# A change to a kernel

A Trainium2 kernel in raw Bass. Each change is traced through the code before it is run; then its result is given, and at the end why.

## The inputs

From the reference program:

~~~python
kernel_name = 'mk_decoder_preln_d1_seqx_r8_14fb7f'
~~~

The reference program's inputs, by name, type and shape:

~~~text
x: float32 [8, 128, 256]
ctx_2048: float32 [8, 128, 256]
mask_Bx1x2048_fk1: float32 [8, 1, 256]
L0_attn_w_qkv: float32 [768, 256]
L0_attn_w_out: float32 [256, 256]
L0_attn_w_c1: float32 [64, 256]
L0_attn_w_c2: float32 [1, 64]
L0_xattn_Wq: float32 [128, 128]
L0_xattn_bq: float32 [128]
L0_xattn_Wk: float32 [128, 128]
L0_xattn_bk: float32 [128]
L0_xattn_Wv: float32 [128, 128]
L0_xattn_bv: float32 [128]
L0_ffn_expert_bias: float32 [8]
L0_ffn_gate_w: float32 [8, 256]
L0_ffn_w1: float32 [8, 128, 256]
L0_ffn_w2: float32 [8, 256, 128]
L0_ffn_w3: float32 [8, 128, 256]
L0_ffn_sw1: float32 [128, 256]
L0_ffn_sw2: float32 [256, 128]
L0_ffn_sw3: float32 [128, 256]
~~~

## The kernel

This version passes the check below. Parts that the changes do not touch are left out, as marked.

~~~python
from contextlib import ExitStack
import concourse.bass as bass
from concourse import mybir
import numpy as np
F32 = mybir.dt.float32
BF16 = mybir.dt.bfloat16
ALU = mybir.AluOpType
ACT = mybir.ActivationFunctionType
AX = mybir.AxisListType
P = 128
B, D = 8, 256
PAIRS = B // 2
H = 16
HD1, HD2 = D // H, P // H
E = 8
KT = D // P
WINDOW = 64
NEG = 1.0e6
MASKED = -1.0e30
EPS = 1e-5
SLOTS = 6
HOLDS = ((slice(0, 3), slice(3, 5)),
         (slice(1, 6, 2), slice(2, 5, 2)))
LOW = (5, 0)
UPPER = (slice(0, 5), slice(1, 6))
MASK_ROW, MASK_ROWS = SLOTS * HD2, 12
MAX_ROW = 96
A_ROWS, B_ROWS = MAX_ROW, MAX_ROW + 3
A0, A1, B0, B1, PV, F0, F1 = 0, 1, 2, 3, 4, 6, 7
BOTH, FIRST, SECOND = slice(0, 2), slice(0, 1), slice(1, 2)
TURN0, TURN1 = PAIRS - 1, PAIRS
def columns(batches):
    return slice(P * batches.start, P * batches.stop)
class Banks:
    def __init__(self, up, gates, down):
        self.up, self.gates, self.down = up, gates, down
def banks_of(batches):
    if batches == FIRST:
        return Banks((A0, A1), B0, F1)
    if batches == SECOND:
        return Banks((B1, PV), PV + 1, F0)
    return Banks((PV, B1), PV + 1, F1)
SELF_BANKS = (F0, A1, B0, B1)
A_BANKS = ((A0, A1, B0, B1), (A0, A1))
NORM_AT = 5
SECOND_AT = 2
ORDER = (E,) + tuple(range(E))
def wait(engine, sem, count):
    if not (isinstance(count, int) and count == 0):
        engine.wait_ge(sem, count)
class Chain:
    def __init__(self, engine, sem, links):
        self.engine, self.sem, self.links = engine, sem, links
    def start(self, turn):
        self.base, self.n = turn * self.links, 0
    def link(self, instruction):
        instruction.then_inc(self.sem, 1)
        self.n += 1
        self.engine.wait_ge(self.sem, self.base + self.n)
    def end(self):
        assert self.n == self.links, self.n
def decoder(nc, x, ctx_in, mask, wqkv, wout, wq, wk, wv, bq, bk, bv, ebias, gate, w13, w2,
            cos, sin, keep_qk, keep_kq, ident, lower, out):
    with ExitStack() as stack:
        def sb(name, shape, dt=F32):
            return stack.enter_context(nc.sbuf_tensor(name, shape, dt))
        def sem(name):
            return stack.enter_context(nc.semaphore(name))
        ps = stack.enter_context(nc.psum_tensor("ps", [P, 8, 512], F32))
# ... lines 70 to 82 left out
        id_f = sb("id_f", [P, P])
# ... lines 84 to 128 left out
        o2s = sb("o2s", [P, 2, D])
        ez = sb("ez", [P, 2, E])
        den = sb("den", [P, 2, E])
        score = sb("score", [P, 2, E])
        biased = sb("biased", [P, 2, E])
        above = sb("above", [P, 2, E, E])
        equal = sb("equal", [P, 2, E, E])
        rank = sb("rank", [P, 2, E])
        gates = sb("gates", [P, 2, E])
        g_bc = sb("g_bc", [P, E, D])
        mrow_q = g_bc[0:B, 0:6, :].bitcast(BF16).rearrange("b e (u t) -> b (e u) t", u=2)
        mrow_k = prob[0:B, 4:7, :].bitcast(BF16).rearrange("b e (u t) -> b (e u) t", u=4)
        u13 = sb("u13", [P, 2, 2, D])
        m_all, m_pen, m_r = u13[0:B, 0, 0], u13[0:B, 0, 1], u13[0:B, 1]
        tanh_u = sb("tanh_u", [P, 2, D])
        u_times_u3 = sb("u_times_u3", [P, 2, D])
        hT = sb("hT", [P, 2, D])
        d_stack1 = nc.dram_tensor("d_stack1", [2, SLOTS, P, 2, D], BF16).ap()
        d_stack2 = nc.dram_tensor("d_stack2", [2, SLOTS, P, 2, D], BF16).ap()
        d_o1 = nc.dram_tensor("d_o1", [H, 32, D], F32).ap()
        d_o2 = nc.dram_tensor("d_o2", [2, H, 32, D], F32).ap()
        d_mrow = nc.dram_tensor("d_mrow", [2, B, MASK_ROWS, D], BF16).ap()
        ld_ident = sem("ld_ident")
        ld_qkv = [sem(f"ld_qkv{n}") for n in range(3)]
        ld_tables = sem("ld_tables")
        ld_keep = sem("ld_keep")
        ld_rest = sem("ld_rest")
        x_ld = sem("x_ld")
        ctx_ld = sem("ctx_ld")
# ... lines 158 to 229 left out
        ln3_chain = sem("ln3_chain")
        xn3_ready = sem("xn3_ready")
        xT3_ps = sem("xT3_ps")
        xT3_sb = sem("xT3_sb")
        logits = sem("logits")
        ez_ready = sem("ez_ready")
        route_chain = sem("route_chain")
        gates_ready = sem("gates_ready")
        g_ps = sem("g_ps")
        g_sb = sem("g_sb")
        up = sem("up")
        u_ready = sem("u_ready")
        th_ready = sem("th_ready")
        wu_ready = sem("wu_ready")
        h_ready = sem("h_ready")
        down = sem("down")
        x3_ready = sem("x3_ready")
        out_st = sem("out_st")
        block = stack.enter_context(nc.Block())
        N_STACK1, N_STACK2 = 16 * 8, 16 * 6
        REST = 12
        def self_parts(engine, isa, j):
            engine.wait_ge(high1, j + 1)
            engine.wait_ge(rope_done, 2 * j + 2)
            isa.tensor_tensor(qk1[:], qk1[:], parts1[:, 0], ALU.subtract).then_inc(rest1_ready, 1)
            engine.wait_ge(mid1, j + 1)
            engine.wait_ge(rest1_ready, j + 1)
            isa.tensor_tensor(parts1[:, 2], qk1[:], parts1[:, 1], ALU.subtract).then_inc(parts1_ready, 1)
        @block.sync
        def _(sp):
            def load_x(j):
                sp.dma_start(x_in[:], x[bass.ds(2 * j, 2)].rearrange("a s d -> s a d")).then_inc(x_ld, 16)
            def load_ctx(i):
                sp.dma_start(ctx_sb[:], ctx_in[bass.ds(2 * i, 2)].rearrange("a s d -> s a d")).then_inc(ctx_ld, 16)
            def load_masks(i):
                sp.dma_start(m_bc[:], mask[bass.ds(2 * i, 2)].rearrange("a o t -> o a t").broadcast_to([P, 2, D])
                             ).then_inc(mbc_ld, 16)
                for a in range(2):
                    sp.dma_start(m_col[:, a, :], mask[bass.ds(2 * i + a, 1)].rearrange("a o (k p) -> p (a o k)", p=P),
                                 allow_slow_non_contiguous=True).then_inc(mbc_ld, 16)
            def self_part(j, c):
                sp.wait_ge((high1, mid1)[c], j + 1)
                for n in range(2):
                    slots = HOLDS[n][c]
                    k = len(range(*slots.indices(SLOTS)))
                    sp.dma_start(d_stack1[n, slots].rearrange("c p t s -> p c (t s)"),
                                 parts1[:, c, n:n + 1, :].broadcast_to([P, k, 2 * D])).then_inc(parts1_st, 16)
            def self_stacks(j):
                sp.wait_ge(parts1_ready, j + 1)
# ... lines 279 to 290 left out
            def self_max(j):
                sp.wait_ge(mT1_sb, j + 1)
                sp.dma_start(stack1[0][MAX_ROW:B_ROWS], mT1[:]).then_inc(mrow1_ld, 16)
            def self_out_store(j, a):
                sp.wait_ge(o1_sb, 2 * j + a + 1)
                sp.dma_start(d_o1[:, :, P * a:P * (a + 1)].rearrange("(g q) r s -> (q r) g s", q=4),
                             o1[:, :, P * a:P * (a + 1)]).then_inc(o1_st[a], 16)
            def self_out_load(j, a):
                cols = slice(P * a, P * (a + 1))
                sp.wait_ge(o1_st[a], 16 * (j + 1))
                for k in range(KT):
                    half = d_o1[8 * k:8 * k + 8, :, cols]
                    sp.dma_start(o1d[:, k, cols], half[:, 0:HD1, :]).then_inc(o1_ld[a], 16)
                    sp.dma_start(o1s[:, k, cols], half[:, HD1:2 * HD1, :]).then_inc(o1_ld[a], 16)
            def self_out(j):
                for a in range(2):
                    self_out_store(j, a)
                for a in range(2):
                    self_out_load(j, a)
            def cross_stacks(i):
                for c, done in enumerate((high2, mid2)):
                    sp.wait_ge(done, i + 1)
                    for n in range(2):
                        slots = HOLDS[n][c]
                        k = len(range(*slots.indices(SLOTS)))
                        sp.dma_start(d_stack2[n, slots].rearrange("c p a t -> p c (a t)"),
                                     parts2[:, c, n:n + 1].rearrange("p n a t -> p n (a t)")
                                     .broadcast_to([P, k, 2 * D])).then_inc(parts2_st, 16)
                sp.wait_ge(parts2_ready, i + 1)
                for a in range(2):
# ... lines 321 to 329 left out
            def cross_mask_rows(i):
                for a in range(2):
                    for n in range(2):
                        rows = d_mrow[n, bass.ds(2 * i + a, 1)].rearrange("a r (o t) -> (a r) o t", o=1)
                        sp.dma_start(stack2[a][n][MASK_ROW:MASK_ROW + MASK_ROWS],
                                     rows.broadcast_to([MASK_ROWS, H, D])).then_inc(stack2_ld[a], 16)
            def cross_max(i, a):
                sp.wait_ge(mT2_sb, 2 * i + a + 1)
                sp.dma_start(stack2[a][0][MAX_ROW:B_ROWS], mT2[:, a, :]).then_inc(mrow2_ld[a], 16)
            def cross_out(i, a):
                sp.wait_ge(o2_sb, 2 * i + a + 1)
                sp.dma_start(d_o2[a].rearrange("(g q) r t -> (q r) g t", q=4), o2[:]).then_inc(o2_st, 16)
                sp.wait_ge(o2_st, 16 * (2 * i + a + 1))
                sp.dma_start(o2d[:, a, :], d_o2[a, :, 0:HD2, :]).then_inc(o2_ld[a], 16)
                sp.dma_start(o2s[:, a, :], d_o2[a, :, HD2:2 * HD2, :]).then_inc(o2_ld[a], 16)
            def body(i, has_self, has_experts):
                if has_self:
                    sp.wait_ge(x1_ready, i + 1)
                    load_x(i + 1)
                wait(sp, exp2, 32 * i)
                cross_mask_rows(i)
                cross_stacks(i)
                if has_self:
                    sp.wait_ge(ctx_proj, i + 1)
                    load_ctx(i + 1)
                if has_experts:
                    store(i - 1)
                if has_self:
                    self_part(i + 1, 0)
                cross_max(i, 0)
                if has_self:
                    self_part(i + 1, 1)
                    self_stacks(i + 1)
                cross_max(i, 1)
                cross_out(i, 0)
                if has_self:
                    self_max(i + 1)
                cross_out(i, 1)
                if has_self:
                    self_out(i + 1)
                if has_self:
                    sp.wait_ge(x2_ready, 2 * i + 2)
                    load_masks(i + 1)
            def store(i):
                sp.wait_ge(x3_ready, i + 1)
                sp.dma_start(out[bass.ds(2 * i, 2)].rearrange("a s d -> s a d"), x2[:]).then_inc(out_st, 16)
            def store_batch(turn, a):
                sp.wait_ge(x3_ready, turn + 1)
                sp.dma_start(out[2 * (PAIRS - 1) + a], x2[:, a, :]).then_inc(out_st, 16)
            load_x(0)
            sp.dma_start(id_f[:], ident).then_inc(ld_ident, 16)
            for n in range(3):
                cols = slice(D * n, D * (n + 1))
# ... lines 383 to 394 left out
            sp.dma_start(d_mrow[1], mrow_k).then_inc(mrow_st, 16)
            self_max(0)
            self_out(0)
            sp.wait_ge(mrow_st, 32)
            sp.wait_ge(fills2, 8)
            body(0, True, False)
            with sp.Fori(1, PAIRS - 1) as i:
                body(i, True, True)
            body(PAIRS - 1, False, True)
            store_batch(TURN0, 0)
            store_batch(TURN1, 1)
            sp.wait_ge(out_st, 16 * (PAIRS + 1))
        @block.tensor
        def _(pe):
            def self_turn(j):
                pe.wait_ge(xn1_ready, j + 1)
                wait(pe, x1_ready, j)
                for k in range(KT):
                    for a in range(2):
                        mm = pe.transpose(ps[:, F0, D * k + P * a:D * k + P * (a + 1)],
                                          xn1[:, a, P * k:P * (k + 1)], id_f[:])
                mm.then_inc(xT1_ps, 1)
            def self_project(j, n):
# ... lines 418 to 426 left out
            def self_project_v(j):
                pe.wait_ge(rope_read, 2 * j + 1)
                if isinstance(j, int) and j == 0:
                    pe.wait_ge(ld_qkv[2], 16)
                for a in range(2):
                    for k in range(KT):
                        mm = pe.matmul(ps[:, F1, D * a:D * (a + 1)], xn1T[:, k, P * a:P * (a + 1)],
                                       wqkv_sb[:, k, 2 * D:3 * D], start=(k == 0), stop=(k == KT - 1))
                mm.then_inc(proj1, 1)
# ... lines 436 to 454 left out
            def self_turn_max(j):
                pe.wait_ge(mparts1_ready, j + 1)
                mT = ps[:, F0, :].bitcast(BF16)
                for a in range(2):
                    mm = pe.transpose(mT[:, P * a:P * (a + 1)], mparts1[:, a], id_b[:])
                mm.then_inc(mT1_ps, 1)
# ... lines 461 to 476 left out
            def self_values(j, c):
                a, g = c // 4, c % 4
                pe.wait_ge(exp1, 8 * j + c + 1)
                if c == 4:
                    pe.wait_ge(o1_sb, 2 * j + 1)
                for n in range(4):
                    mm = pe.matmul(ps[32 * n:32 * n + 32, F1, P * g:P * (g + 1)], v1[:, a, 4 * g + n, :],
                                   prob[:, c, P * n:P * (n + 1)], start=True, stop=True)
                mm.then_inc(values1, 1)
            def self_step(j, c):
                if c < 8:
                    self_exp_scores(j, c)
                if c > 0:
                    self_values(j, c - 1)
            def self_project_out(j, a):
                pe.wait_ge(attn_ready, 2 * j + a + 1)
                for k in range(KT):
                    mm = pe.matmul(ps[:, F0, D * a:D * (a + 1)], attnT[:, k, P * a:P * (a + 1)],
                                   wout_sb[:, k, :], start=(k == 0), stop=(k == KT - 1))
                mm.then_inc(oproj, 1)
# ... lines 497 to 506 left out
            def cross_project(i):
                pe.wait_ge(xn2_ready, i + 1)
                for a in range(2):
                    mm = pe.matmul(ps[:, A0 + a, 0:D], wx_sb[:, 0, :], xn2[:, a, :], start=True, stop=True)
                mm.then_inc(q2_proj, 1)
            def cross_max_scores(i, a, chunks):
                for c in chunks:
# ... lines 514 to 520 left out
                    elif a == 1:
                        pe.wait_ge(max2_done, 32 * i + 16 + c - 1 if c >= 2 else 32 * i + 13 + c)
                    for n in range(2):
                        h = 2 * (c % 8) + n
# ... lines 525 to 528 left out
            def cross_turn_max(i, a):
                pe.wait_ge(mparts2_ready, 2 * i + a + 1)
                if a == 0:
                    wait(pe, o2_sb, 2 * i)
                mT = ps[:, (PV, A0)[a], :].bitcast(BF16)
                for t in range(2):
                    mm = pe.transpose(mT[:, P * t:P * (t + 1)], mparts2[:, a, t], id_b[:])
                mm.then_inc(mT2_ps, 1)
# ... lines 537 to 564 left out
            def cross_half(i, scores, values, t):
                if scores is not None:
                    cross_exp_scores(i, scores[0], 4 * scores[1] + 2 * t)
                if values is not None:
                    cross_values(i, *values, t)
            def experts_prepare(i, batches=BOTH, has_self=False):
                bank, rows = banks_of(batches), range(batches.start, batches.stop)
                pe.wait_ge(xn3_ready, i + 1)
                for k in range(KT):
                    for a in rows:
                        mm = pe.transpose(ps[:, bank.up[0], D * k + P * a:D * k + P * (a + 1)],
                                          xn3[:, a, P * k:P * (k + 1)], id_f[:])
                mm.then_inc(xT3_ps, 1)
                pe.wait_ge(xT3_sb, i + 1)
                if has_self:
                    pe.wait_ge(o1_sb, 2 * i + 4)
                for a in rows:
                    for k in range(KT):
                        mm = pe.matmul(ps[:, bank.down, E * a:E * (a + 1)], xn3T[:, k, P * a:P * (a + 1)],
                                       gate_sb[:, k, :], start=(k == 0), stop=(k == KT - 1))
                mm.then_inc(logits, 1)
            def expert_up(i, n, batches=BOTH):
                e, u, cols = ORDER[n], 9 * i + n, columns(batches)
                if n > 1:
                    pe.wait_ge(u_ready, u - 1)
                for w in range(2):
                    for k in range(KT):
                        mm = pe.matmul(ps[:, banks_of(batches).up[n % 2], D * w + cols.start:D * w + cols.stop],
                                       w13_sb[:, e, k, w, :], xn3T[:, k, cols], start=(k == 0), stop=(k == KT - 1))
                mm.then_inc(up, 1)
            def experts_gates(i, q, batches=BOTH):
                if q == 0:
                    pe.wait_ge(gates_ready, i + 1)
                else:
                    pe.wait_ge(g_sb, 4 * i + q)
                for n in range(2):
                    for a in range(batches.start, batches.stop):
                        e = 2 * q + n
                        mm = pe.matmul(ps[:, banks_of(batches).gates, D * n + P * a:D * n + P * (a + 1)],
                                       gates[:, a, e:e + 1].broadcast_to([P, P]), id_f[:], start=True, stop=True)
                mm.then_inc(g_ps, 1)
            def expert_down(i, n, batches=BOTH):
                e = ORDER[n]
                pe.wait_ge(h_ready, 9 * i + n + 1)
                for a in range(batches.start, batches.stop):
                    mm = pe.matmul(ps[:, banks_of(batches).down, D * a:D * (a + 1)], hT[:, n % 2, P * a:P * (a + 1)],
                                   w2_sb[:, e, :], start=(n == 0 and a == batches.start), stop=(n == E),
                                   skip_group_check=True)
                mm.then_inc(down, 1)
            def experts_first(i, batches=BOTH):
                expert_up(i, 0, batches)
                experts_gates(i, 0, batches)
                expert_up(i, 1, batches)
            def experts_rest(i, batches=BOTH, has_self=False):
                expert_up(i, 2, batches)
                for n in range(E + 1):
                    if n < 3:
                        experts_gates(i, n + 1, batches)
                    if n + 3 <= E:
                        expert_up(i, n + 3, batches)
                    expert_down(i, n, batches)
                    if n == 7 and has_self:
                        self_turn(i + 2)
                    if n == 6 and batches == FIRST:
                        experts_prepare(TURN1, SECOND)
            def body(i, has_self, has_experts):
                j = i + 1
                cross_project(i)
                if has_experts:
                    experts_rest(i - 1, has_self=has_self)
                elif has_self:
                    self_turn(j)
                for step in range(3):
                    if has_experts:
                        cross_max_scores(i, 0, range(4 * step, 4 * step + 4))
                    if step == 0 and has_experts:
                        pe.wait_ge(x3_ready, i)
                    if has_self:
                        if step < 2:
                            self_project(j, step)
                        else:
                            self_project_v(j)
                cross_max_scores(i, 0, range(12 if has_experts else 0, 16))
                cross_max_scores(i, 1, range(2))
                cross_turn_max(i, 0)
                cross_max_scores(i, 1, range(2, 8))
                for t in range(2):
                    cross_half(i, (0, 0), None, t)
                    cross_max_scores(i, 1, range(8 + 2 * t, 10 + 2 * t))
                for t in range(2):
                    cross_half(i, (0, 1), (0, 0), t)
                    cross_max_scores(i, 1, range(12 + 2 * t, 14 + 2 * t))
                cross_half(i, (0, 2), (0, 1), 0)
                cross_turn_max(i, 1)
                cross_half(i, (0, 2), (0, 1), 1)
                if has_self:
                    self_max_scores(j, range(1))
                for n, (scores, values) in enumerate((((0, 3), (0, 2)), ((1, 0), (0, 3)), ((1, 1), None))):
                    for t in range(2):
                        cross_half(i, scores, values, t)
                        if has_self:
                            self_max_scores(j, range(2 * n + t + 1, 2 * n + t + 2))
                cross_half(i, None, (1, 0), 0)
                if has_self:
                    self_max_scores(j, range(7, 8))
                cross_half(i, None, (1, 0), 1)
                for g in (2, 3):
                    for t in range(2):
                        cross_half(i, (1, g), (1, g - 1), t)
                        if has_self and (g, t) == (2, 0):
                            self_turn_max(j)
                for t in range(2):
                    cross_half(i, None, (1, 3), t)
                if has_self:
                    for c in range(9):
                        self_step(j, c)
                    cross_project_context(j)
                    experts_prepare(i, has_self=True)
                    for a in range(2):
                        self_project_out(j, a)
                    experts_first(i)
# ... lines 686 to 710 left out
        def _(act):
            def self_tokens(j):
                act.wait_ge(xT1_ps, j + 1)
                act.copy(xn1T[:].rearrange("p k s -> p (k s)"), ps[:, F0, :]).then_inc(xT1_sb, 1)
            def self_split(j):
                act.wait_ge(rope_done, 2 * j + 2)
                act.copy(parts1[:, 0], qk1[:]).then_inc(high1, 1)
                act.wait_ge(proj1, 3 * j + 3)
                if isinstance(j, int) and j == 0:
                    act.wait_ge(fills1, 3)
                act.copy(v1[:, :, :, 0:HD1], ps[:, F1, :].rearrange("p (a h d) -> p a h d", a=2, h=H)
                         ).then_inc(v1_ready, 1)
                act.wait_ge(rest1_ready, j + 1)
                act.copy(parts1[:, 1], qk1[:]).then_inc(mid1, 1)
            def self_turn_max(j):
                act.wait_ge(mT1_ps, j + 1)
                act.copy(mT1[:], ps[0:3 * H, F0, :].bitcast(BF16)[:, 0:D]).then_inc(mT1_sb, 1)
            def self_exponential(j, c):
                act.wait_ge(scores_b1, 8 * j + c + 1)
                if c == 0:
                    if isinstance(j, int) and j == 0:
                        act.wait_ge(mrow_st, 32)
                    else:
                        act.wait_ge(values2, 8 * j)
                act.activation(prob[:, c, :], ps[:, SELF_BANKS[c % 4], :], ACT.Exp,
                               scale=float(HD1) ** -0.5).then_inc(exp1, 1)
            def self_out(j, a):
                act.wait_ge(values1, 8 * j + 4 * a + 4)
                wait(act, o1_st[a], 16 * j)
                act.copy(o1[:, :, P * a:P * (a + 1)], ps[:, F1, :].rearrange("p (g s) -> p g s", g=4)
                         ).then_inc(o1_sb, 1)
            def turn_max(i, a):
                act.wait_ge(mT2_ps, 2 * i + a + 1)
                act.copy(mT2[:, a, :], ps[0:3 * H, (PV, A0)[a], :].bitcast(BF16)[:, 0:D]).then_inc(mT2_sb, 1)
            def exponentials(i, a, heads):
                for h in heads:
                    u = 16 * a + h
                    act.wait_ge(scores_b2, 32 * i + u + 1)
                    if u < 8:
                        wait(act, values2, 8 * i)
                    elif h % 4 == 0:
                        act.wait_ge(values2, 8 * i + u // 4 - 1)
                    act.activation(prob[:, h % 8, :], ps[:, B0 + h % 2, :], ACT.Exp).then_inc(exp2, 1)
            def cross_out(i, a):
                act.wait_ge(values2, 8 * i + 4 * a + 4)
                wait(act, o2_st, 16 * (2 * i + a))
                act.copy(o2[:].rearrange("p g s -> p (g s)"), ps[:, PV:PV + 2, :].rearrange("p b n -> p (b n)")
                         ).then_inc(o2_sb, 1)
            def cross_high(i):
                act.wait_ge(qk2_done, 2 * i + 2)
                for a in range(2):
                    ins = act.copy(parts2[:, 0, :, a], qk2[:, a])
                ins.then_inc(high2, 1)
            def cross_mid(i):
                act.wait_ge(rest2_ready, i + 1)
                for a in range(2):
                    ins = act.copy(parts2[:, 1, :, a], qk2[:, a])
                ins.then_inc(mid2, 1)
            def experts_tokens(i, batches=BOTH):
                cols = columns(batches)
                act.wait_ge(xT3_ps, i + 1)
                act.copy(xn3T[:, :, cols],
                         ps[:, banks_of(batches).up[0], :].rearrange("p (k s) -> p k s", k=KT)[:, :, cols]
                         ).then_inc(xT3_sb, 1)
            def experts_logits(i, batches=BOTH):
                act.wait_ge(logits, i + 1)
                act.activation(ez[:, batches, :].rearrange("p a e -> p (a e)"),
                               ps[:, banks_of(batches).down, E * batches.start:E * batches.stop], ACT.Exp, scale=-1.0
                               ).then_inc(ez_ready, 1)
            def tanh_up(i, n, batches=BOTH):
                cols = columns(batches)
                act.wait_ge(u_ready, 9 * i + n + 1)
                if n >= 2 or batches == SECOND:
                    act.wait_ge(h_ready, 9 * i + n - 1)
                act.activation(tanh_u[:, n % 2, cols], u13[:, n % 2, 0, cols], ACT.Tanh, scale=0.5).then_inc(th_ready, 1)
            def experts_gates(i, q, batches=BOTH):
                cols = columns(batches)
                act.wait_ge(g_ps, 4 * i + q + 1)
                act.copy(g_bc[:, 2 * q:2 * q + 2, cols],
                         ps[:, banks_of(batches).gates, :].rearrange("p (e t) -> p e t", e=2)[:, :, cols]
                         ).then_inc(g_sb, 1)
            def experts_rest(i, first, batches=BOTH):
                for n in range(first, E + 1):
                    tanh_up(i, n, batches)
                    if 0 < n < 3:
                        experts_gates(i, n + 1, batches)
                    if n == 7 and batches == FIRST:
                        experts_tokens(TURN1, SECOND)
            def residual_base(i):
                act.wait_ge(x1_ready, i + 1)
                wait(act, out_st, 16 * i)
                act.copy(x2[:], x1[:]).then_inc(x2_based, 1)
            def body(i, has_self, has_experts):
                j, f = i + 1, i - 1
                if has_experts:
                    experts_gates(f, 1)
                cross_high(i)
                if has_experts:
                    tanh_up(f, 1)
                    experts_gates(f, 2)
                cross_mid(i)
                if has_experts:
                    experts_rest(f, 2)
                if has_self:
                    self_tokens(j)
                    self_split(j)
                turn_max(i, 0)
                residual_base(i)
                exponentials(i, 0, range(10))
                turn_max(i, 1)
                exponentials(i, 0, range(10, 16))
                exponentials(i, 1, range(4))
                cross_out(i, 0)
                exponentials(i, 1, range(4, 10))
                if has_self:
                    self_turn_max(j)
                exponentials(i, 1, range(10, 16))
                cross_out(i, 1)
                if has_self:
                    for c in range(8):
                        self_exponential(j, c)
                        if c == 4:
                            self_out(j, 0)
                    self_out(j, 1)
                    experts_tokens(i)
                    experts_logits(i)
                    experts_gates(i, 0)
                    tanh_up(i, 0)
            act.dma_start(cos_sb[:], cos).then_inc(ld_tables, 16)
            act.dma_start(sin_sb[:], sin).then_inc(ld_tables, 16)
            act.dma_start(keep_f[:, 0, :], keep_qk).then_inc(ld_keep, 16)
            act.dma_start(keep_f[:, 1, :], keep_kq).then_inc(ld_keep, 16)
            act.dma_start(m_all[:], mask.rearrange("b o t -> b (o t)")).then_inc(mall_ld, 16)
            self_tokens(0)
            for n, w in enumerate((wq, wk, wv)):
                act.dma_start(wx_sb[:, n, :], w).then_inc(ld_rest, 16)
            act.dma_start(bqk_sb[:, 0:1], bq).then_inc(ld_rest, 16)
            act.dma_start(bqk_sb[:, 1:2], bk).then_inc(ld_rest, 16)
            act.dma_start(bv_sb[:], bv.broadcast_to([P, P])).then_inc(ld_rest, 16)
            act.dma_start(ebias_sb[:], ebias.broadcast_to([P, E])).then_inc(ld_rest, 16)
            act.dma_start(gate_sb[:], gate.rearrange("(k p) n -> p k n", p=P)).then_inc(ld_rest, 16)
            act.dma_start(lower_sb[:].rearrange("p e f -> p (e f)"), lower.broadcast_to([P, E * E])).then_inc(ld_rest, 16)
            self_split(0)
            self_turn_max(0)
# ... lines 855 to 857 left out
                    self_out(0, 0)
            self_out(0, 1)
            body(0, True, False)
            with act.Fori(1, PAIRS - 1) as i:
                body(i, True, True)
            body(PAIRS - 1, False, True)
            experts_tokens(TURN0, FIRST)
            for turn, batches in ((TURN0, FIRST), (TURN1, SECOND)):
                experts_logits(turn, batches)
                experts_gates(turn, 0, batches)
                tanh_up(turn, 0, batches)
                experts_gates(turn, 1, batches)
                experts_rest(turn, 1, batches)
        @block.gpsimd
        def _(pool):
            nc.gpsimd.memset(minus_half[:], -0.5).then_inc(small_fills, 1)
            def inverse_deviation(which, turn):
                pool.wait_ge(var_ready[which], turn + 1)
                nc.gpsimd.tensor_tensor(rstd[:], var_eps[:], minus_half[:], ALU.pow).then_inc(rstd_ready[which], 1)
            def self_sine(j):
                for n in range(2):
                    pool.wait_ge(rope_read, 2 * j + n + 1)
                    part = swapped[:, n, :].rearrange("p (g s) -> p g s", g=4)
                    nc.gpsimd.tensor_tensor(part, part, sin_sb[:].rearrange("p (o s) -> p o s", o=1)
                                            .broadcast_to([P, 4, P]), ALU.mult).then_inc(sin_done, 1)
            def cross_mask_values(i):
                pool.wait_ge(v2t_ready, i + 1)
                pool.wait_ge(mbc_ld, 48 * (i + 1))
                wait(pool, values2, 8 * i)
                for n in range(4):
                    keep = m_col[:, n // 2, n % 2:n % 2 + 1].rearrange("p (o u) -> p o u", o=1)
                    ins = nc.gpsimd.tensor_tensor(v2[:, n, :, 0:HD2], v2t[:, n, :].rearrange("p (h d) -> p h d", h=H),
                                                  keep.broadcast_to([P, H, HD2]), ALU.mult)
                ins.then_inc(v2_ready, 1)
            def expert_product(i, n, batches=BOTH):
                u, cols = 9 * i + n, columns(batches)
                pool.wait_ge(u_ready, u + 1)
                if n >= 2 or batches == SECOND:
                    pool.wait_ge(h_ready, u - 1)
                nc.gpsimd.tensor_tensor(u_times_u3[:, n % 2, cols], u13[:, n % 2, 0, cols], u13[:, n % 2, 1, cols], ALU.mult
                                        ).then_inc(wu_ready, 1)
            def body(i, has_self, has_experts):
                j, f = i + 1, i - 1
                inverse_deviation(1, i)
                if has_experts:
                    expert_product(f, 0)
                    expert_product(f, 1)
                cross_mask_values(i)
                if has_experts:
                    for n in range(2, NORM_AT + 1):
                        expert_product(f, n)
                if has_self:
                    inverse_deviation(0, j)
                if has_experts:
                    for n in range(NORM_AT + 1, E + 1):
                        expert_product(f, n)
                if has_self:
                    self_sine(j)
                    self_parts(pool, nc.gpsimd, j)
                inverse_deviation(2, i)
# ... lines 918 to 946 left out
        def _(dve):
            v = nc.vector
            ln = [Chain(dve, s, 2) for s in (ln1_chain, ln2_chain, ln3_chain)]
            def layer_norm(which, turn, src, xn, ready, batches=BOTH):
                chain = ln[which]
                chain.start(turn)
# ... lines 953 to 959 left out
                v.tensor_scalar(var_eps[:, batches], moments[:, batches, 1:2], EPS, None, ALU.add).then_inc(var_ready[which], 1)
                dve.wait_ge(rstd_ready[which], turn + 1)
                for a in range(batches.start, batches.stop):
                    ins = v.tensor_scalar(xn[:, a, :], src[:, a, :], moments[:, a, 0:1], rstd[:, a, :],
# ... lines 964 to 991 left out
            mp2 = Chain(dve, mp2_chain, 3)
            def max_parts(chain, turn, top, rest, parts, ready):
                parts = parts[:, :, 0:3 * H].rearrange("p t (c h) -> p t c h", c=3)
                chain.start(turn)
                chain.link(v.tensor_scalar(parts[:, :, 0, :], top, -1.0, None, ALU.mult))
                chain.link(v.scalar_tensor_tensor(rest, top, -1.0, parts[:, :, 0, :], ALU.mult, ALU.subtract))
                chain.link(v.tensor_copy(parts[:, :, 1, :], rest))
                v.tensor_tensor(parts[:, :, 2, :], rest, parts[:, :, 1, :], ALU.subtract).then_inc(ready, 1)
                chain.end()
            def self_norm(j):
                dve.wait_ge(x_ld, 16 * (j + 1))
                wait(dve, xT1_ps, j)
                layer_norm(0, j, x_in, xn1, xn1_ready)
            def self_rope(j, n):
                dve.wait_ge(proj1, 3 * j + n + 1)
                v.tensor_tensor(qk1[:, n, :].rearrange("p (g s) -> p g s", g=4),
                                ps[:, (F1, F0)[n], :].rearrange("p (g s) -> p g s", g=4),
                                cos_sb[:].rearrange("p (o s) -> p o s", o=1).broadcast_to([P, 4, P]), ALU.mult)
                v.stream_shuffle(swapped[:, n, :], ps[:, (F1, F0)[n], :], [lane ^ H for lane in range(32)]
                                 ).then_inc(rope_read, 1)
            def self_rope_sum(j, n):
                dve.wait_ge(rope_read, 2 * j + n + 1)
                dve.wait_ge(sin_done, 2 * j + n + 1)
                v.tensor_tensor(qk1[:, n, :], qk1[:, n, :], swapped[:, n, :], ALU.add).then_inc(rope_done, 1)
            def self_max(j):
                for c in range(8):
                    a, h0 = c // 4, 4 * (c % 4)
                    dve.wait_ge(scores_a1, 8 * j + c + 1)
                    v.tensor_reduce(max1[:, a, h0:h0 + 4], ps[:, (F0, F1)[c % 2], :].rearrange("p (g s) -> p g s", g=4),
                                    AX.X, ALU.max).then_inc(max1_done, 1)
                dve.wait_ge(max1_done, 8 * (j + 1))
                max_parts(mp1, j, max1[:], mrest1[:], mparts1, mparts1_ready)
            def self_normalise(j, a):
                cols = slice(P * a, P * (a + 1))
                dve.wait_ge(o1_ld[a], 64 * (j + 1))
                v.reciprocal(o1s[:, :, cols], o1s[:, :, cols]).then_inc(o1_inverse, 1)
                dve.wait_ge(o1_inverse, 2 * j + a + 1)
                v.tensor_tensor(attnT[:, :, cols], o1d[:, :, cols], o1s[:, :, cols], ALU.mult).then_inc(attn_ready, 1)
            def self_residual(j):
                dve.wait_ge(oproj, 2 * j + 2)
                wait(dve, x2_based, j)
                v.tensor_tensor(x1[:].rearrange("p a d -> p (a d)"), ps[:, F0, :],
                                x_in[:].rearrange("p a d -> p (a d)"), ALU.add).then_inc(x1_ready, 1)
            x2c = Chain(dve, x2_chain, 3)
            def cross_norm(i):
                dve.wait_ge(x1_ready, i + 1)
                wait(dve, q2_proj, i)
                layer_norm(1, i, x1, xn2, xn2_ready)
# ... lines 1040 to 1050 left out
            def cross_value_bias(i):
                dve.wait_ge(ctx_proj, i + 1)
                wait(dve, v2_ready, i)
                v.tensor_tensor(v2t[:], ps[:, B0, :].rearrange("p (n c) -> p n c", n=4),
                                bv_sb[:].rearrange("p (o c) -> p o c", o=1).broadcast_to([P, 4, P]), ALU.add
                                ).then_inc(v2t_ready, 1)
            def cross_rest(i):
                dve.wait_ge(high2, i + 1)
                for a in range(2):
                    ins = v.tensor_tensor(qk2[:, a], qk2[:, a], parts2[:, 0, :, a], ALU.subtract)
                ins.then_inc(rest2_ready, 1)
            def cross_low(i):
                dve.wait_ge(mid2, i + 1)
                dve.wait_ge(rest2_ready, i + 1)
                for a in range(2):
                    ins = v.tensor_tensor(parts2[:, 2, :, a], qk2[:, a], parts2[:, 1, :, a], ALU.subtract)
                ins.then_inc(parts2_ready, 1)
            def cross_max_parts(i, a):
                dve.wait_ge(max2_done, 32 * i + 16 * a + 16)
                max_parts(mp2, 2 * i + a, max2[:, a], mrest2[:, a], mparts2[:, a], mparts2_ready)
            def cross_max(i, a, chunks):
                for c in chunks:
                    dve.wait_ge(scores_a2, 32 * i + 16 * a + c + 1)
                    v.tensor_reduce(max2[:, a, c // 8, 2 * (c % 8):2 * (c % 8) + 2],
                                    ps[:, A_BANKS[a][c % len(A_BANKS[a])], :].rearrange("p (g s) -> p g s", g=2), AX.X, ALU.max
                                    ).then_inc(max2_done, 1)
            def cross_out(i, a):
                x2c.start(2 * i + a)
                dve.wait_ge(o2_ld[a], 32 * (i + 1))
                x2c.link(v.reciprocal(o2s[:, a, :], o2s[:, a, :]))
                x2c.link(v.tensor_tensor(o2d[:, a, :], o2d[:, a, :], o2s[:, a, :], ALU.mult))
                x2c.link(v.tensor_tensor(o2d[:, a, :], o2d[:, a, :], m_bc[:, a, :], ALU.mult))
                dve.wait_ge(x2_based, i + 1)
                v.tensor_tensor(x2[:, a, :], x2[:, a, :], o2d[:, a, :], ALU.add).then_inc(x2_ready, 1)
                x2c.end()
            route = Chain(dve, route_chain, 7)
            def experts_norm(i, batches=BOTH):
                dve.wait_ge(x2_ready, 2 * PAIRS if batches == SECOND else 2 * i + batches.stop)
                layer_norm(2, i, x2, xn3, xn3_ready, batches)
            def read_up(i, n, batches=BOTH):
                cols = columns(batches)
                dve.wait_ge(up, 9 * i + n + 1)
                if n >= 2 or batches == SECOND:
                    dve.wait_ge(th_ready, 9 * i + n - 1)
                    dve.wait_ge(wu_ready, 9 * i + n - 1)
                src = ps[:, banks_of(batches).up[n % 2], :].rearrange("p (w t) -> p w t", w=2)[:, :, cols]
                if ORDER[n] == E:
                    ins = v.tensor_copy(u13[:, n % 2, :, cols], src)
                else:
                    dve.wait_ge(g_sb, 4 * i + ORDER[n] // 2 + 1)
                    gate_row = g_bc[:, ORDER[n]:ORDER[n] + 1, cols]
                    ins = v.tensor_tensor(u13[:, n % 2, :, cols], src,
                                          gate_row.broadcast_to([P, 2, cols.stop - cols.start]), ALU.mult)
                ins.then_inc(u_ready, 1)
            def hidden(i, n, batches=BOTH):
                cols = columns(batches)
                dve.wait_ge(th_ready, 9 * i + n + 1)
                dve.wait_ge(wu_ready, 9 * i + n + 1)
                if n >= 2 or batches == SECOND:
                    dve.wait_ge(down, 9 * i + n - 1)
                v.scalar_tensor_tensor(hT[:, n % 2, cols], tanh_u[:, n % 2, cols], 1.0, u_times_u3[:, n % 2, cols],
                                       ALU.add, ALU.mult).then_inc(h_ready, 1)
            def experts_route(i, batches=BOTH):
                b, nb = batches, batches.stop - batches.start
                dve.wait_ge(ez_ready, i + 1)
# ... lines 1116 to 1118 left out
                route.link(v.tensor_tensor(biased[:, b], score[:, b],
                                           ebias_sb[:].rearrange("p (o e) -> p o e", o=1).broadcast_to([P, nb, E]),
                                           ALU.add))
                other = biased[:, b].rearrange("p a (o f) -> p a o f", o=1).broadcast_to([P, nb, E, E])
                own = biased[:, b].rearrange("p a (e o) -> p a e o", o=1).broadcast_to([P, nb, E, E])
                v.tensor_tensor(above[:, b], other, own, ALU.is_gt)
                route.link(v.tensor_tensor(equal[:, b], other, own, ALU.is_equal))
# ... lines 1126 to 1130 left out
                v.scalar_tensor_tensor(gates[:, b], rank[:, b], 2.0, score[:, b], ALU.is_lt, ALU.mult
                                       ).then_inc(gates_ready, 1)
                route.end()
            def experts_rest(i, first, batches=BOTH, meanwhile=None):
                for n in range(first, E + 1):
                    read_up(i, n, batches)
                    hidden(i, n - 1, batches)
                    if n == NORM_AT and meanwhile is not None:
                        self_norm(meanwhile)
                    if n == SECOND_AT and batches == FIRST:
                        cross_out(PAIRS - 1, 1)
                        experts_norm(TURN1, SECOND)
                hidden(i, E, batches)
                if batches == FIRST:
                    experts_route(TURN1, SECOND)
                dve.wait_ge(down, 9 * (i + 1))
                v.scalar_tensor_tensor(x2[:, batches], ps[:, banks_of(batches).down, :]
                                       .rearrange("p (a d) -> p a d", a=2)[:, batches], 0.5,
                                       x2[:, batches], ALU.mult, ALU.add).then_inc(x3_ready, 1)
            def body(i, has_self, has_experts):
                j, f = i + 1, i - 1
                cross_norm(i)
                if has_experts:
                    read_up(f, 0)
                    read_up(f, 1)
                cross_bias(i)
                if has_experts:
                    hidden(f, 0)
                cross_rest(i)
                if has_experts:
                    read_up(f, 2)
                    hidden(f, 1)
                cross_low(i)
                if has_experts:
                    experts_rest(f, 3, meanwhile=j if has_self else None)
                    for step in range(4):
                        cross_max(i, 0, range(4 * step, 4 * step + 4))
                        if has_self and step < 2:
                            self_rope(j, step)
                        if has_self and 0 < step < 3:
                            self_rope_sum(j, step - 1)
                else:
                    self_norm(j)
                    for n in range(2):
                        self_rope(j, n)
                    for n in range(2):
                        self_rope_sum(j, n)
                    cross_max(i, 0, range(16))
                cross_max_parts(i, 0)
                cross_max(i, 1, range(16))
                cross_max_parts(i, 1)
                if has_self:
                    self_max(j)
                cross_out(i, 0)
                if has_self:
                    cross_out(i, 1)
                    experts_norm(i)
                    cross_value_bias(j)
                    for a in range(2):
                        self_normalise(j, a)
                    experts_route(i)
                    self_residual(j)
# ... lines 1193 to 1195 left out
            dve.wait_ge(ld_keep, 32)
            v.tensor_copy(id_b[:], id_f[:]).then_inc(consts, 1)
            v.tensor_copy(keep_sb[:], keep_f[:].rearrange("p n (o s) -> p n o s", o=1).broadcast_to([P, 2, 4, P])
                          ).then_inc(consts, 1)
# ... lines 1200 to 1223 left out
def _tables():
    inv = 1.0 / 10000.0 ** (np.arange(0, HD1, 2, dtype=np.float32) / HD1)
    angle = np.outer(inv, np.arange(P, dtype=np.float32)).astype(np.float32)
    sign = np.where(np.arange(HD1 // 2) % 2 == 0, -1.0, 1.0)[:, None]
    cos = np.repeat(np.cos(angle), H, axis=0).astype(np.float32)
    sin = np.repeat(np.sin(angle) * sign, H, axis=0).astype(np.float32)
    q, k = np.arange(P)[:, None], np.arange(P)[None, :]
    keep = np.where((q - k >= 0) & (q - k < WINDOW), 0.0, MASKED).astype(np.float32)
    lower = (np.arange(E)[None, :] < np.arange(E)[:, None]).astype(np.float32).reshape(1, E * E)
    return cos, sin, keep, np.ascontiguousarray(keep.T), np.eye(P, dtype=np.float32), lower
def kernel(**inputs):
# ... lines 1235 to 1240 left out
    rows = np.concatenate([own, D + own, 2 * D + np.arange(D)])
# ... lines 1242 to 1257 left out
    for name, a in arrays.items():
        a = np.ascontiguousarray(a)
        feed[f"in_{name}"] = a
        args.append(nc.dram_tensor(f"in_{name}", a.shape, mybir.dt.from_np(a.dtype), kind="ExternalInput").ap())
    args.append(nc.dram_tensor("out_0", (B, P, D), F32, kind="ExternalOutput").ap())
# ... lines 1263 to 1266 left out
~~~

## The check

Each version is built for the chip and then run in the instruction-level simulator with its race detector on. The run must end, and the outputs must be finite and agree with the reference within bounds. A version can fail by a data race, a semaphore race, a deadlock, NaN or inf, wrong values, a read of memory that it has not written, or a refusal by the build. The simulator fills memory that was never written with NaN and refuses most reads of bytes that still belong to an earlier tile.

## Change 1, to the kernel above

~~~diff
--- before.py
+++ after.py
@@ -135,6 +135,7 @@
         equal = sb("equal", [P, 2, E, E])
         rank = sb("rank", [P, 2, E])
         gates = sb("gates", [P, 2, E])
+        gT = sb("gT", [E, D])
         g_bc = sb("g_bc", [P, E, D])
         mrow_q = g_bc[0:B, 0:6, :].bitcast(BF16).rearrange("b e (u t) -> b (e u) t", u=2)
         mrow_k = prob[0:B, 4:7, :].bitcast(BF16).rearrange("b e (u t) -> b (e u) t", u=4)
@@ -145,6 +146,7 @@
         hT = sb("hT", [P, 2, D])
         d_stack1 = nc.dram_tensor("d_stack1", [2, SLOTS, P, 2, D], BF16).ap()
         d_stack2 = nc.dram_tensor("d_stack2", [2, SLOTS, P, 2, D], BF16).ap()
+        d_gates = nc.dram_tensor("d_gates", [E, D], F32).ap()
         d_o1 = nc.dram_tensor("d_o1", [H, 32, D], F32).ap()
         d_o2 = nc.dram_tensor("d_o2", [2, H, 32, D], F32).ap()
         d_mrow = nc.dram_tensor("d_mrow", [2, B, MASK_ROWS, D], BF16).ap()
@@ -236,7 +238,9 @@
         route_chain = sem("route_chain")
         gates_ready = sem("gates_ready")
         g_ps = sem("g_ps")
-        g_sb = sem("g_sb")
+        gT_sb = sem("gT_sb")
+        g_st = sem("g_st")
+        g_ld = [sem(f"g_ld{q}") for q in range(E // 2)]
         up = sem("up")
         u_ready = sem("u_ready")
         th_ready = sem("th_ready")
@@ -342,6 +346,15 @@
                 sp.wait_ge(o2_st, 16 * (2 * i + a + 1))
                 sp.dma_start(o2d[:, a, :], d_o2[a, :, 0:HD2, :]).then_inc(o2_ld[a], 16)
                 sp.dma_start(o2s[:, a, :], d_o2[a, :, HD2:2 * HD2, :]).then_inc(o2_ld[a], 16)
+            def gate_rows(i, batches=BOTH):
+                cols = columns(batches)
+                sp.wait_ge(gT_sb, i + 1)
+                sp.dma_start(d_gates[:, cols], gT[:, cols]).then_inc(g_st, 16)
+                sp.wait_ge(g_st, 16 * (i + 1))
+                for q in range(E // 2):
+                    rows = d_gates[2 * q:2 * q + 2, cols].rearrange("(o e) t -> o e t", o=1)
+                    sp.dma_start(g_bc[:, 2 * q:2 * q + 2, cols],
+                                 rows.broadcast_to([P, 2, cols.stop - cols.start])).then_inc(g_ld[q], 16)
             def body(i, has_self, has_experts):
                 if has_self:
                     sp.wait_ge(x1_ready, i + 1)
@@ -370,6 +383,7 @@
                 if has_self:
                     sp.wait_ge(x2_ready, 2 * i + 2)
                     load_masks(i + 1)
+                    gate_rows(i)
             def store(i):
                 sp.wait_ge(x3_ready, i + 1)
                 sp.dma_start(out[bass.ds(2 * i, 2)].rearrange("a s d -> s a d"), x2[:]).then_inc(out_st, 16)
@@ -401,6 +415,8 @@
             with sp.Fori(1, PAIRS - 1) as i:
                 body(i, True, True)
             body(PAIRS - 1, False, True)
+            gate_rows(TURN0, FIRST)
+            gate_rows(TURN1, SECOND)
             store_batch(TURN0, 0)
             store_batch(TURN1, 1)
             sp.wait_ge(out_st, 16 * (PAIRS + 1))
@@ -592,16 +608,10 @@
                         mm = pe.matmul(ps[:, banks_of(batches).up[n % 2], D * w + cols.start:D * w + cols.stop],
                                        w13_sb[:, e, k, w, :], xn3T[:, k, cols], start=(k == 0), stop=(k == KT - 1))
                 mm.then_inc(up, 1)
-            def experts_gates(i, q, batches=BOTH):
-                if q == 0:
-                    pe.wait_ge(gates_ready, i + 1)
-                else:
-                    pe.wait_ge(g_sb, 4 * i + q)
-                for n in range(2):
-                    for a in range(batches.start, batches.stop):
-                        e = 2 * q + n
-                        mm = pe.matmul(ps[:, banks_of(batches).gates, D * n + P * a:D * n + P * (a + 1)],
-                                       gates[:, a, e:e + 1].broadcast_to([P, P]), id_f[:], start=True, stop=True)
+            def experts_gates(i, batches=BOTH):
+                pe.wait_ge(gates_ready, i + 1)
+                for a in range(batches.start, batches.stop):
+                    mm = pe.transpose(ps[0:E, banks_of(batches).gates, P * a:P * (a + 1)], gates[:, a, :], id_f[:])
                 mm.then_inc(g_ps, 1)
             def expert_down(i, n, batches=BOTH):
                 e = ORDER[n]
@@ -613,13 +623,11 @@
                 mm.then_inc(down, 1)
             def experts_first(i, batches=BOTH):
                 expert_up(i, 0, batches)
-                experts_gates(i, 0, batches)
+                experts_gates(i, batches)
                 expert_up(i, 1, batches)
             def experts_rest(i, batches=BOTH, has_self=False):
                 expert_up(i, 2, batches)
                 for n in range(E + 1):
-                    if n < 3:
-                        experts_gates(i, n + 1, batches)
                     if n + 3 <= E:
                         expert_up(i, n + 3, batches)
                     expert_down(i, n, batches)
@@ -783,17 +791,13 @@
                 if n >= 2 or batches == SECOND:
                     act.wait_ge(h_ready, 9 * i + n - 1)
                 act.activation(tanh_u[:, n % 2, cols], u13[:, n % 2, 0, cols], ACT.Tanh, scale=0.5).then_inc(th_ready, 1)
-            def experts_gates(i, q, batches=BOTH):
+            def experts_gates(i, batches=BOTH):
                 cols = columns(batches)
-                act.wait_ge(g_ps, 4 * i + q + 1)
-                act.copy(g_bc[:, 2 * q:2 * q + 2, cols],
-                         ps[:, banks_of(batches).gates, :].rearrange("p (e t) -> p e t", e=2)[:, :, cols]
-                         ).then_inc(g_sb, 1)
+                act.wait_ge(g_ps, i + 1)
+                act.copy(gT[:, cols], ps[0:E, banks_of(batches).gates, cols]).then_inc(gT_sb, 1)
             def experts_rest(i, first, batches=BOTH):
                 for n in range(first, E + 1):
                     tanh_up(i, n, batches)
-                    if 0 < n < 3:
-                        experts_gates(i, n + 1, batches)
                     if n == 7 and batches == FIRST:
                         experts_tokens(TURN1, SECOND)
             def residual_base(i):
@@ -802,12 +806,9 @@
                 act.copy(x2[:], x1[:]).then_inc(x2_based, 1)
             def body(i, has_self, has_experts):
                 j, f = i + 1, i - 1
-                if has_experts:
-                    experts_gates(f, 1)
                 cross_high(i)
                 if has_experts:
                     tanh_up(f, 1)
-                    experts_gates(f, 2)
                 cross_mid(i)
                 if has_experts:
                     experts_rest(f, 2)
@@ -834,7 +835,7 @@
                     self_out(j, 1)
                     experts_tokens(i)
                     experts_logits(i)
-                    experts_gates(i, 0)
+                    experts_gates(i)
                     tanh_up(i, 0)
             act.dma_start(cos_sb[:], cos).then_inc(ld_tables, 16)
             act.dma_start(sin_sb[:], sin).then_inc(ld_tables, 16)
@@ -864,9 +865,8 @@
             experts_tokens(TURN0, FIRST)
             for turn, batches in ((TURN0, FIRST), (TURN1, SECOND)):
                 experts_logits(turn, batches)
-                experts_gates(turn, 0, batches)
+                experts_gates(turn, batches)
                 tanh_up(turn, 0, batches)
-                experts_gates(turn, 1, batches)
                 experts_rest(turn, 1, batches)
         @block.gpsimd
         def _(pool):
@@ -1097,7 +1097,7 @@
                 if ORDER[n] == E:
                     ins = v.tensor_copy(u13[:, n % 2, :, cols], src)
                 else:
-                    dve.wait_ge(g_sb, 4 * i + ORDER[n] // 2 + 1)
+                    dve.wait_ge(g_ld[ORDER[n] // 2], 16 * (i + 1))
                     gate_row = g_bc[:, ORDER[n]:ORDER[n] + 1, cols]
                     ins = v.tensor_tensor(u13[:, n % 2, :, cols], src,
                                           gate_row.broadcast_to([P, 2, cols.stop - cols.start]), ALU.mult)
~~~

### Trace

1. Hunks in order.
   - SBUF gains `gT` [8, 256] fp32, and DRAM gains `d_gates` [8, 256] fp32.
   - `g_sb` goes; `gT_sb`, `g_st` and four `g_ld[q]` come.
   - SP gains `gate_rows`, called at the end of `body` when `has_self`, and twice in the tail.
   - PE `experts_gates` becomes one transpose per batch into `ps[0:E, gates bank]`, one `g_ps` per turn. The calls for q = 1..3 go.
   - ACT `experts_gates` copies 8 rows into `gT`. The later copies go.
   - DVE `read_up` waits on `g_ld[ORDER[n] // 2]` at `16 * (i + 1)` instead of `g_sb`.

2. Sizes and names. `gT` costs 1 KiB per partition; the full total cannot be formed because declarations are left out. Semaphores grow by five. Changed helpers are called as `experts_gates(i, batches)` in `experts_first` and with matching arguments in the printed ACT code. The PE tail is left out, so nothing is assumed about it.

3. Is the transpose legal, and does it give the same numbers? The input is `gates[:, a, :]`, [128, 8] fp32; the identity is `id_f`, [128, 128]; the output is [8, 128] fp32 in one bank at partition 0. The Trainium skill gives `out = in.T @ identity` and says transposes write the input dtype, so row e, column t holds gates[t, e].
   - The old matmul put gates[t, e] in every partition m at column t. The new DMA broadcasts row e to 128 partitions, so `g_bc[p, e, 128*a + t]` has the same value.
   - ACT reads 8 partitions of PSUM and writes fp32 SBUF, which is legal. The values match.

4. DMA shapes. For BOTH, `cols` is 0:256; for FIRST 0:128; for SECOND 128:256. Store: [8, w] to [8, w]. Load: `d_gates[2q:2q+2, cols]` becomes [1, 2, w], broadcast to [128, 2, w], the shape of `g_bc[:, 2q:2q+2, cols]`. q = 0..3 covers rows 0..7. Every DRAM byte read was stored in the same call, after `sp.wait_ge(g_st, 16 * (i + 1))`. Shapes agree and nothing unwritten is read.

5. Turn counts. PAIRS = 4. `body(0)` and the loop trips i = 1, 2 call `gate_rows` for 0, 1, 2; `body(3)` does not; the tail calls it with TURN0 = 3 and TURN1 = 4.
   - `g_st` reaches 16, 32, 48, 64, 80, and SP waits for each before going on.
   - `gT_sb` and `g_ps` count one per turn: ACT calls at the end of bodies 0, 1, 2 and in the two tail turns, making 5.
   - DVE waits `g_ld[q]` at 16 for turn 0 (in `body(1)`, f = 0), 32, 48, 64, 80. The counts match.

6. Can an increment of one turn meet another turn's wait? Loads of turn i + 1 on `g_ld[q]` are issued only after `gT_sb` is i + 2. That needs `g_ps`, then `gates_ready` i + 2, raised by DVE in `experts_route(i + 1)`. Before that DVE has run `read_up(i, 1..8)`, whose expert numbers 0..7 wait all four `g_ld`. Each semaphore has one DMA in flight and the full 16 is awaited, the form the Trainium skill asks for.

7. Is `g_bc` overwritten under a reader? DVE reads of turn i precede `hidden(i, 8)`, which waits `th_ready` and `wu_ready`; those follow `u_ready` of the last read. `experts_route(i + 1)` comes later on DVE, and its `gates_ready` feeds PE, ACT and SP before the new load. In the tail `experts_route(TURN1, SECOND)` also stands after `hidden(i, E, batches)`. This is closed by completion semaphores.

8. What of the alias `mrow_q` over `g_bc[0:B, 0:6]`? It is read by the early `d_mrow` stores. SP runs `sp.wait_ge(mrow_st, 32)` before `body(0)`, and the first `gate_rows(0)` ends that body. The stores have landed.

9. Reuse of `gT`, `d_gates` and `gates`.
   - `gT` is rewritten by ACT at turn i + 1 after `g_ps` i + 2. Backwards: PE waited `gates_ready`, DVE had waited `g_ld` of turn i, and SP issued those loads after `g_st`, so the store has finished reading `gT`.
   - `d_gates` is overwritten only after the same four `g_ld` values, so its broadcast reads are complete.
   - DVE rewrites `gates` in route i + 1. The PE transpose of turn i finished before `g_ps`, hence before `gT_sb`, `g_st`, `g_ld` and the DVE wait. The lost `g_sb` edge is replaced.

10. PSUM banks. `Banks(up, gates, down)`: BOTH uses gates bank PV + 1 = 5, FIRST uses B0 = 2, SECOND uses 5.
    - One turn now has a single write group and one ACT read, so the removed `g_sb` wait between groups q guards nothing that remains.
    - In `body`, before the new write, bank 5 was read by ACT in `cross_out(i, 1)`. PE in `experts_prepare` waits `o1_sb` 2i + 4, raised by a later ACT instruction whose queue the Trainium skill calls strict FIFO. The read is also behind `x2_ready` → `xn3_ready`, through `o2_sb`, the SP stores and `o2_ld`.
    - For SECOND, `experts_norm(TURN1, SECOND)` waits `x2_ready` 8, which follows `cross_out(3, 1)` and so the ACT read of bank 5.
    - After the copy: PE reaches `cross_values` into bank 5 only after `expert_down`. That waits `h_ready`, whose DVE producer followed `g_ld`, which followed `gT_sb`. No collision is found there.
    - FIRST in B0: the last user among printed lines is the exponentials' read. `xn3_ready` for TURN0 needs `x2_ready` 7, which comes only from batch 0; the tail PE and `cross_values` lines are left out. The old q = 0 group wrote the same bank behind the same `gates_ready`; directly, `experts_logits(TURN0)` on ACT follows all exponentials in FIFO order, and `ez_ready` gates route and thus PE. That closes it.

11. Do the new SP waits form a cycle? In `body(i)`, `gate_rows(i)` waits for ACT `experts_gates(i)`. That needs PE `experts_first(i)`, after `self_project_out(j, a)`, which needs `attn_ready`, which needs `o1_ld` from `self_out(i + 1)`, issued earlier in the same SP body. It also needs DVE `experts_route(i)`, which needs `ez_ready` and nothing later on SP.
    - The next body's `x1_ready` wait follows. DVE `read_up(f, 1)` before `cross_bias(i)` waits for a load already issued by SP, so `high2` still arrives.

12. Tail cycle? `gate_rows(TURN0, FIRST)` follows `cross_out(3, 1)`, whose loads DVE needs at n = 2. `gate_rows(TURN1, SECOND)` now stands before `store_batch(TURN0, 0)`, so the store is late. `gT_sb` 5 needs ACT to finish TURN0's experts and DVE to run `experts_route(TURN1, SECOND)`, which precedes the TURN0 `x3_ready`. None waits for `out_st`; the only printed ACT wait on it is `residual_base` with i up to 3, value 48, met by stores 0..2. No cycle.

13. Weighing. No fault was found. The riskiest new access is the DMA write to `g_bc` while DVE might still multiply by the old rows. It is closed by `sp.wait_ge(gT_sb, i + 1)`, whose chain passes through `gates_ready` after the last `read_up`. Remaining doubt lies in left-out lines and the SBUF total. The forecast is a pass.

Verdict before the run: it passes the check (chance of passing: 88 in 100).

### Result

The version passed the check. It also gave the right result on a Trainium2 chip.

## Why change 1 passed

A near version failed with a semaphore race:

~~~text
SemaphoreRace: DVE (I-3479) waits for semaphore $201 g_ld >= 16, which can be met by SP (I-178) (incremented it to 16) and also by SP (I-181) (incremented it to 64): on hardware the wait may pass after either.
~~~

From that version to this one:

~~~diff
--- before.py
+++ after.py
@@ -241,5 +241,5 @@
         gT_sb = sem("gT_sb")
         g_st = sem("g_st")
-        g_ld = sem("g_ld")
+        g_ld = [sem(f"g_ld{q}") for q in range(E // 2)]
         up = sem("up")
         u_ready = sem("u_ready")
@@ -355,5 +355,5 @@
                     rows = d_gates[2 * q:2 * q + 2, cols].rearrange("(o e) t -> o e t", o=1)
                     sp.dma_start(g_bc[:, 2 * q:2 * q + 2, cols],
-                                 rows.broadcast_to([P, 2, cols.stop - cols.start])).then_inc(g_ld, 16)
+                                 rows.broadcast_to([P, 2, cols.stop - cols.start])).then_inc(g_ld[q], 16)
             def body(i, has_self, has_experts):
                 if has_self:
@@ -1098,5 +1098,5 @@
                     ins = v.tensor_copy(u13[:, n % 2, :, cols], src)
                 else:
-                    dve.wait_ge(g_ld, 64 * i + 16 * (ORDER[n] // 2 + 1))
+                    dve.wait_ge(g_ld[ORDER[n] // 2], 16 * (i + 1))
                     gate_row = g_bc[:, ORDER[n]:ORDER[n] + 1, cols]
                     ins = v.tensor_tensor(u13[:, n % 2, :, cols], src,
~~~

The place most likely to break is the DVE read of `g_bc`, whose rows now arrive by four DMAs per turn instead of ACT copies that ran in queue order. `gate_rows` issues all four with no wait between them. They may finish in any order.

The line that keeps this right is `g_ld = [sem(f"g_ld{q}") for q in range(E // 2)]`, used as `.then_inc(g_ld[q], 16)` and `dve.wait_ge(g_ld[ORDER[n] // 2], 16 * (i + 1))`. Each count then belongs to one DMA per turn. The next turn's DMA on it follows `gates_ready`, which DVE raises only after passing this turn's waits.

The near version put all four on one `g_ld` and waited for `64 * i + 16 * (ORDER[n] // 2 + 1)`. Its message says that `g_ld >= 16` can be met by SP I-178 and also by I-181. These are likely the q = 0 and q = 3 loads of turn 0, so 16 need not mean that rows 0 and 1 landed. The message decides the case. The Trainium skill's DMA page gives the same rule: one semaphore per in-flight slot, since engine completions of a later DMA fill the count. The near version on a chip: not run.

The trace in hindsight. The forecast was right. Step 6 decided it: it asked whether another DMA can meet a wait on `g_ld[q]`, and showed one DMA in flight per semaphore. Steps 5 and 9 support it with counts of 16 to 80 and the chain back through `g_st` and `g_ld`. Step 13 named the overwrite of old `g_bc` rows as the riskiest access, while the near run failed at the completion count that step 6 had closed. For the tail turns, steps 5, 6 and 10 lean partly on PE and DVE tail code that is left out, and step 10 on the unprinted `cross_values`. The build's success settles the open SBUF total, and the simulator's pass settles those doubts for its checks; the separate chip run gave the right result.

To carry over. When engine copies that ran in order are replaced by several DMAs issued without waits between them, check that no wait for part of the data can be met by another part's DMA, and that each increment the wait does not count, the next turn's included, is ordered after the wait or after the increments that it counts.
